# Graph attention layer followed by a shared and top-two routed expert FFN

A Trainium2 kernel in raw Bass, and a series of changes to it. Each change is traced through the code, then its result is given.

The kernel normalises 16 tiles of 128 rows and builds values and queries with float32r products split into high and low parts. It then runs masked attention with a row maximum, a second normalisation and a router that picks two of eight experts per token. Rows go through `x2row` to `tokens`, and Pool scatters routed copies to `slots`. The expert phase takes one tile at a time through `e_x`: the first 16 tiles use the shared expert, the later ones use the routed experts up to a count held in `table`, and Pool adds each result `y` into `acc`. Each engine runs its own instruction stream, ordered against the others by named semaphores, and SP finally copies `acc` to `out`.

## The inputs

The reference program's inputs, by name, type and shape:

~~~text
x: float32 [2048, 512]
adj: float32 [2048, 2048]
L0_gnn_W_q: float32 [512, 512]
L0_gnn_b_q: float32 [512]
L0_gnn_W_k: float32 [512, 512]
L0_gnn_b_k: float32 [512]
L0_gnn_W_v: float32 [512, 512]
L0_gnn_b_v: float32 [512]
L0_ffn_Wr: float32 [512, 8]
L0_ffn_Wg_s: float32 [512, 1024]
L0_ffn_Wu_s: float32 [512, 1024]
L0_ffn_Wd_s: float32 [1024, 512]
L0_ffn_Wg: float32 [8, 512, 1024]
L0_ffn_Wu: float32 [8, 512, 1024]
L0_ffn_Wd: float32 [8, 1024, 512]
~~~

## The kernel

This version passes the check below. Parts that the changes do not touch are left out, as marked.

~~~python
from contextlib import ExitStack
import concourse.bass as bass
from concourse import mybir
F32 = mybir.dt.float32
F32R = mybir.dt.float32r
I32 = mybir.dt.int32
U32 = mybir.dt.uint32
ALU = mybir.AluOpType
ACT = mybir.ActivationFunctionType
AX = mybir.AxisListType.X
P = 128
LN_EPS = 1e-5
MASKED = -10000.0
def gnn_moe(nc, x, adj, w_q, b_q, w_k, b_k, w_v, b_v, w_r, wg_s, wu_s, wd_s, wg, wu, wd, out):
    T, D = x.shape
    E, _, F = wg.shape
    NT = T // P
    DC = D // P
    FC = F // P
    KB = T // 512
    KG = T // 512
    SCALE = 1.0 / float(D) ** 0.5
    STAGES = E + 1
    MAX_TILES = NT + 2 * T // P + E
    SLOT_TILES = MAX_TILES + 2
    ROW = D + 2
    assert D == 512 and F == 1024 and E == 8 and NT == 16
    acc = nc.dram_tensor("acc", [T + P, D], F32, kind="Internal").ap()
    tokens = nc.dram_tensor("tokens", [T, ROW], F32, kind="Internal").ap()
    slots = nc.dram_tensor("slots", [(SLOT_TILES - NT) * P, ROW], F32, kind="Internal").ap()
    with ExitStack() as ctx:
        BASE = 16512
        def at(name, offset, shape, dtype=F32):
            return nc.alloc_sbuf_tensor_at(name, shape, dtype, offset=BASE + offset)
        K = 1024
        ctx.enter_context(nc.sbuf_tensor("arena", [P, 207 * K], mybir.dt.uint8))
        xnT = {"h": at("xnT_h", 0, [P, DC, T], F32R), "l": at("xnT_l", 32 * K, [P, DC, T], F32R)}
        v = {"h": at("v_h", 64 * K, [P, NT, D], F32R), "l": at("v_l", 96 * K, [P, NT, D], F32R)}
        A = {"h": at("A_h", 128 * K, [P, DC, D], F32R), "l": at("A_l", 136 * K, [P, DC, D], F32R)}
# ... lines 40 to 75 left out
        def keep(name, shape, dtype=F32):
            n = 4
            for k in shape[1:]:
                n *= k
            t = at(name, small[0], shape, dtype)
            small[0] += -(-n // 32) * 32
            assert small[0] <= 207 * K
            return t
# ... lines 84 to 136 left out
        bank = [ctx.enter_context(nc.psum_tensor(f"bank{n}", [P, 512], F32)) for n in range(8)]
        sems = {}
        def sem(name):
            if name not in sems:
                sems[name] = ctx.enter_context(nc.semaphore(name))
            return sems[name]
        def wait(eng, name, value):
            if isinstance(value, int) and value <= 0:
                return
            eng.wait_ge(sem(name), value)
        def apart(eng):
            eng.wait_ge(sem("consts"), 1)
        def rows(a, t):
            return a[bass.ds(t * P, P), :]
        PASSES = (("h", "h"), ("h", "l"), ("l", "h"))
        def product(pe, o, lhs, rhs, chunks, first=True, last=True):
            n = 0
            for c in chunks:
                for a, b in PASSES:
                    n += 1
                    mm = pe.matmul(o, lhs(a, c), rhs(b, c), start=first and n == 1,
                                   stop=last and n == 3 * len(chunks))
            return mm
        block = ctx.enter_context(nc.Block())
        SPLIT_GU = 2 * DC
        SPLIT_DN = 4
        UNPLACED = 2
        EARLY = 12
        def queries_follow(j, b, nxt):
            return nxt and b == 0 and (not isinstance(j, int) or j + 1 < NT // 2)
        @block.sync
        def _(sp):
# ... lines 169 to 175 left out
            def load_x(t, b):
                sp.dma_start(x_t[:, b, :], rows(x, t)).then_inc(sem(f"x_in{b}"), 16)
            load_x(0, 0)
            load_x(1, 1)
            with sp.Fori(1, NT // 2) as j:
                for b in range(2):
                    wait(sp, "ln1_done", 2 * j + b - 1)
# ... lines 183 to 186 left out
            def attention_step(i, b, after):
                if not isinstance(i, int) or i < NT - 1:
                    wait(sp, "scored", 4 * i + 4)
                    sp.dma_start(adj_t[:], rows(adj, i + 1)).then_inc(sem("adj_in"), 16)
                if not isinstance(i, int) or i < NT:
                    wait(sp, "x1_done", i - 1)
                    sp.dma_start(x_t[:, b, :], rows(x, i)).then_inc(sem(f"xr_in{b}"), 16)
                if after:
# ... lines 195 to 197 left out
                    wait(sp, "x2meta", i)
                    sp.dma_start(rows(tokens, i - 1), x2row[:]).then_inc(sem("x2_out"), 16)
            attention_step(0, 0, False)
            attention_step(1, 1, True)
            with sp.Fori(1, NT // 2 - 1) as j:
                attention_step(2 * j, 0, True)
                attention_step(2 * j + 1, 1, True)
            attention_step(NT - 2, 0, True)
            attention_step(NT - 1, 1, True)
            wait(sp, "scores", 4 * NT)
            for m, w in enumerate((wg_s, wu_s)):
                sp.dma_start(gu_raw[0][m][:], w.rearrange("(c p) f -> p c f", p=P)).then_inc(sem("gu_in"), 16)
            attention_step(NT, 0, True)
            wait(sp, "ranked", NT)
            wait(sp, "x1_out", 16 * NT)
            wait(sp, "x2_out", 16 * NT)
            sp.wait_ge(sem("pad_out"), 16 * (SLOT_TILES - NT + 1))
            sp.dma_start(dn_raw[:], wd_s.rearrange("(c p) d -> p c d", p=P)).then_inc(sem("dn_in"), 16)
            sp.dma_start(e_x[:], rows(tokens, 0)).then_inc(sem("e_x_in"), 16)
            def load_send(t, k):
                sp.dma_start(send[:, k, :], rows(tokens, t)).then_inc(sem(f"send_in{k}"), 16)
            for k in range(4):
                load_send(k // 2, k)
            with sp.Fori(1, NT // 2) as j:
                for k in range(4):
                    sp.wait_ge(sem(f"sent{k}"), j * 16)
# ... lines 224 to 227 left out
            def load_gate_up(e, s):
                for m, w in enumerate((wg, wu)):
                    sp.dma_start(gu_raw[s][m][:], w[bass.ds(e, 1), :, :].rearrange("e (c p) f -> p (e c) f", p=P)).then_inc(sem("gu_in"), 16)
            def load_down(e):
                wait(sp, "dn_l", SPLIT_DN * (e + 1))
                sp.dma_start(dn_raw[:], wd[bass.ds(e, 1), :, :].rearrange("e (c p) d -> p (e c) d", p=P)).then_inc(sem("dn_in"), 16)
            load_gate_up(0, 1)
# ... lines 235 to 237 left out
            load_down(1)
            with sp.Fori(1, E // 2) as j:
                for s in range(2):
                    e = 2 * j + s
                    end = sp.value_load(table[0:1, bass.ds(e, 1)], min_val=NT, max_val=MAX_TILES)
                    wait(sp, "up_done", end)
                    load_gate_up(e, 1 - s)
                    load_down(e)
            n_tiles = sp.value_load(table[0:1, E + 1:E + 2], min_val=NT, max_val=MAX_TILES)
            wait(sp, "e_x_in", n_tiles * 16 + 32)
            wait(sp, "added", n_tiles * 16)
            half = T // 2
            sp.dma_start(out[0:half, :], acc[0:half, :]).then_inc(sem("out"), 16)
            sp.dma_start(out[half:T, :], acc[half:T, :]).then_inc(sem("out"), 16)
            sp.wait_ge(sem("out"), 32)
        @block.gpsimd
        def _(pool):
            pool.memset(ident[:], 0.0).then_inc(sem("pz"), 1)
            pool.memset(before[:], 1.0).then_inc(sem("pz"), 1)
            pool.memset(ones[:], 1.0).then_inc(sem("consts"), 1)
            pool.memset(neg_half[:], -0.5).then_inc(sem("consts"), 1)
            pool.memset(base[:], 0.0).then_inc(sem("consts"), 1)
            pool.iota(iota8[:], pattern=[[1, E]], base=0, channel_multiplier=0,
                      allow_small_or_imprecise_dtypes=True).then_inc(sem("consts"), 1)
            pool.iota(tok[:], pattern=[[P, NT]], base=0, channel_multiplier=1).then_inc(sem("tok"), 1)
            pool.wait_ge(sem("pz"), 2)
            pool.affine_select(out=ident[:], in_=ident[:], compare_op=ALU.not_equal, fill=1.0, base=0,
                               pattern=[[-1, P]], channel_multiplier=1).then_inc(sem("consts"), 1)
            pool.affine_select(out=before[:], in_=before[:], compare_op=ALU.is_gt, fill=0.0, base=0,
                               pattern=[[1, P]], channel_multiplier=-1).then_inc(sem("consts"), 1)
            pool.memset(padrow[:, 0:D + 1], 0.0).then_inc(sem("pad"), 1)
            pool.iota(padrow[:, D + 1:ROW].bitcast(I32), pattern=[[0, 1]], base=T, channel_multiplier=1).then_inc(sem("pad"), 1)
            def power(n):
                wait(pool, "var", n)
                pool.tensor_tensor(rstd[:], var_e[:], neg_half[:], ALU.pow).then_inc(sem("rstd"), 1)
            with pool.Fori(0, NT // 2) as j:
                for b in range(2):
                    t = 2 * j + b
                    power(t + 1)
                    pool.wait_ge(sem("xT1_l"), t + 1)
                    pool.tensor_copy(xnT["l"][:, :, bass.ds(t * P, P)],
                                     xT1["l"][:, b, :, :].bitcast(F32)).then_inc(sem("xnT_l"), 1)
            pool.wait_ge(sem("pad"), 2)
            pool.dma_start(acc[T:T + P, :], padrow[:, 0:D]).then_inc(sem("pad_out"), 16)
            with pool.Fori(0, SLOT_TILES - NT) as t:
                pool.dma_start(rows(slots, t), padrow[:]).then_inc(sem("pad_out"), 16)
            pool.wait_ge(sem("tok"), 1)
            with pool.Fori(0, NT) as t:
                wait(pool, "x2_out", t * 16)
                apart(pool)
                pool.memset(x2row[:, D:D + 1], 1.0).then_inc(sem("x2meta0"), 1)
                pool.wait_ge(sem("x2meta0"), t + 1)
                pool.tensor_copy(x2row[:, D + 1:ROW].bitcast(I32), tok[:, bass.ds(t, 1)]).then_inc(sem("x2meta"), 1)
                power(NT + t + 1)
            def add(g):
                pool.wait_ge(sem("y_done"), g + 1)
                apart(pool)
                pool.indirect_dma_start(acc, bass.IndirectOffsetOnAxis(ap=meta[:, 1:2].bitcast(I32), axis=0),
                                        y[:], None, compute_op=ALU.add).then_inc(sem("added"), 16)
                pool.wait_ge(sem("added"), g * 16 + 16)
            pool.wait_ge(sem("pad_out"), 16 * (SLOT_TILES - NT + 1))
            with pool.Fori(0, UNPLACED) as g:
                add(g)
            pool.wait_ge(sem("table"), 1)
            with pool.Fori(0, NT // 2) as j:
                add(j + UNPLACED)
                for k in range(4):
                    n = 4 * j + k
                    t = 2 * j + k // 2
                    pool.wait_ge(sem(f"send_in{k}"), j * 16 + 16)
                    pool.tensor_copy(send[:, k, D:D + 1], routes[:, bass.ds(t, 1), 2 * E + 2 + k % 2]).then_inc(sem("addressed"), 1)
                    pool.tensor_copy(idx[:, k:k + 1], pos_i[:, k % 2, bass.ds(t, 1)]).then_inc(sem("addressed"), 1)
                    pool.wait_ge(sem("addressed"), 2 * n + 2)
                    apart(pool)
                    pool.indirect_dma_start(slots, bass.IndirectOffsetOnAxis(ap=idx[:, k:k + 1], axis=0),
                                            send[:, k, :], None).then_inc(sem(f"sent{k}"), 16)
            n_tiles = pool.value_load(table[0:1, E + 1:E + 2], min_val=NT, max_val=MAX_TILES)
            with pool.Fori(NT // 2 + UNPLACED, n_tiles) as g:
                add(g)
        @block.tensor
        def _(pe):
            pe.wait_ge(sem("consts"), 6)
            pe.wait_ge(sem("in_wv"), 16)
            for c in range(DC):
# ... lines 322 to 340 left out
            pe.wait_ge(sem("c2_done"), 2)
            def before_attention(t, b, this, prev):
                if this:
                    wait(pe, "ln1_done", t + 1)
                    wait(pe, "xT1_l", t - 1)
                    for c in range(DC):
                        mm = pe.transpose(bank[b][:, c * P:(c + 1) * P], xn[:, b, c * P:(c + 1) * P], ident[:])
                    mm.then_inc(sem("xn_turned"), 1)
                if prev:
                    wait(pe, "xT1_l", t)
                    wait(pe, "v_f_done", t - 2)
                    product(pe, bank[3 - b][:], lambda a, c: xT1[a][:, 1 - b, c, :],
                            lambda b_, c: wvT[b_][:, c, :], range(DC)).then_inc(sem("v_ps"), 1)
                    wait(pe, "sq_done", t - 2)
                    for n in range(2 * DC):
                        mm = pe.matmul(bank[5 - b][:, 0:2], xT1["hl"[n // DC]][:, 1 - b, n % DC, :],
                                       c2[:, n % DC, :], start=n == 0, stop=n == 2 * DC - 1)
                    mm.then_inc(sem("sq_ps"), 1)
            before_attention(0, 0, True, False)
            before_attention(1, 1, True, True)
            with pe.Fori(1, NT // 2) as j:
                before_attention(2 * j, 0, True, True)
                before_attention(2 * j + 1, 1, True, True)
            before_attention(NT, 0, False, True)
            def queries(j, half):
                for c in range(2):
                    m = 2 * half + c
                    mm = product(pe, bank[7][:, c * 256:(c + 1) * 256], lambda a, d: A[a][:, d, m * P:(m + 1) * P],
                                 lambda b, d: xnT[b][:, d, bass.ds(j * 256, 256)], range(DC))
                mm.then_inc(sem("y_ps"), 1)
            def scores(i, b, n):
                wait(pe, "scored", 4 * (i - 1) + n + 1)
                product(pe, bank[n][:], lambda a, c: yT[a][:, c, b * P:(b + 1) * P],
                        lambda b_, c: xnT[b_][:, c, n * 512:(n + 1) * 512], range(DC)).then_inc(sem("scores"), 1)
            def turn(i, b, g):
                wait(pe, "exp_done", i + 1)
                wait(pe, "pT_l", 4 * i + g - 1)
                for c in range(4):
                    k = 4 * g + c
                    mm = pe.transpose(bank[4 + g % 2][:, c * P:(c + 1) * P], sc[:, b, k * P:(k + 1) * P], ident[:])
                mm.then_inc(sem("p_turned"), 1)
            def attend(i, g):
                wait(pe, "pT_l", 4 * i + g + 1)
                if g == 0:
                    wait(pe, "relu_done", i)
                product(pe, bank[6][:], lambda a, c: pT[a][:, g % 2, c * P:(c + 1) * P],
                        lambda b, c: v[b][:, 4 * g + c, :], range(4), first=g == 0, last=g == 3
                        ).then_inc(sem("attended"), 1)
            def attention_step(j, b, this=True, nxt=True, prev=True):
                i = 2 * j + b
                if nxt:
# ... lines 392 to 398 left out
                if prev:
                    wait(pe, "x2_done", i)
                    wait(pe, "ranked", i - 1)
                    for c in range(DC):
                        mm = pe.transpose(bank[7][:, c * P:(c + 1) * P], x2row[:, c * P:(c + 1) * P], ident[:])
                    mm.then_inc(sem("x2_turned"), 1)
                if nxt:
# ... lines 406 to 429 left out
                if prev:
# ... lines 431 to 434 left out
                    pe.matmul(bank[7][:, 0:E], before[:], both[:], start=True, stop=True)
                    pe.matmul(bank[7][:, E:2 * E], ones[:], both[:], start=True, stop=True).then_inc(sem("counted"), 1)
            pe.wait_ge(sem("xnT_h"), NT)
            pe.wait_ge(sem("xnT_l"), NT)
# ... lines 439 to 454 left out
            def turn_rows(g):
                wait(pe, "e_x_in", g * 16 + 16)
                wait(pe, "e_xT_l", g)
                for c in range(DC):
                    mm = pe.transpose(bank[7][:, c * P:(c + 1) * P], e_x[:, c * P:(c + 1) * P], ident[:])
                mm.then_inc(sem("x_turned"), 1)
            def expert_tile(g, s):
                def project(m, f, read):
                    wait(pe, read, g)
                    n = 2 * f + m
                    return product(pe, bank[n][:], lambda a, c: e_xT[a][:, c, :],
                                   lambda b, c: (gu_h if b == "h" else gu_l)[s][m][:, c, f * 512:(f + 1) * 512], range(DC))
                def turn_hidden(f):
                    wait(pe, f"hid{f}", g + 1)
                    wait(pe, f"hT_l{f}", g)
                    for c in range(4):
                        mm = pe.transpose(bank[4 + f][:, c * P:(c + 1) * P], hid[:, f, c * P:(c + 1) * P], ident[:])
                    mm.then_inc(sem(f"h_turned{f}"), 1)
                def down(chunks):
                    return product(pe, bank[6][:], lambda a, c: hT[a][:, c, :],
                                   lambda b, c: (dn_h if b == "h" else dn_l)[:, c, :], chunks,
                                   first=chunks[0] == 0, last=chunks[-1] == FC - 1)
                wait(pe, "e_xT_l", g + 1)
                project(0, 0, "silu0").then_inc(sem("gate0"), 1)
                project(1, 0, "hid0").then_inc(sem("up0"), 1)
                project(0, 1, "silu1").then_inc(sem("gate1"), 1)
                turn_hidden(0)
                project(1, 1, "hid1").then_inc(sem("up_done"), 1)
                wait(pe, "hT_l0", g + 1)
                wait(pe, "y_done", g)
                down(range(0, 2))
                turn_hidden(1)
                down(range(2, 4))
                turn_rows(g + 1)
                wait(pe, "hT_l1", g + 1)
                down(range(4, FC)).then_inc(sem("down_done"), 1)
            turn_rows(0)
            pe.wait_ge(sem("gu_l"), SPLIT_GU)
            pe.wait_ge(sem("dn_l"), SPLIT_DN)
            with pe.Fori(0, NT) as g:
                expert_tile(g, 0)
            pe.wait_ge(sem("table"), 1)
            with pe.Fori(0, E // 2) as j:
                for k in range(2):
                    e = 2 * j + k
                    first = pe.value_load(table[0:1, bass.ds(e + 1, 1)], min_val=NT, max_val=MAX_TILES)
                    end = pe.value_load(table[0:1, bass.ds(e + 2, 1)], min_val=NT, max_val=MAX_TILES)
                    pe.wait_ge(sem("gu_l"), e * SPLIT_GU + 2 * SPLIT_GU)
                    pe.wait_ge(sem("dn_l"), e * SPLIT_DN + 2 * SPLIT_DN)
                    with pe.Fori(first, end) as g:
                        expert_tile(g, 1 - k)
        @block.scalar
        def _(act):
            def copy(o, i, scale=None):
                return act.activation(o, i, ACT.Copy) if scale is None else act.activation(o, i, ACT.Copy, scale=scale)
            act.wait_ge(sem("in_wk"), 16)
            copy(wk["h"][:], wk_raw[:]).then_inc(sem("wqk_h"), 1)
            act.wait_ge(sem("in_wq"), 16)
# ... lines 513 to 520 left out
            act.wait_ge(sem("wqk_l"), 2)
            def before_attention(t, b, this, prev):
                if this:
                    wait(act, "xn_turned", t + 1)
                    wait(act, "sq_ps", t - 1)
                    wait(act, "xnT_h", t - 1)
                    wait(act, "xT1_l", t - 1)
                    copy(xT1["h"][:, b, :, :], bank[b][:].rearrange("p (c q) -> p c q", c=DC)).then_inc(sem("xT1_h"), 1)
                    wait(act, "xT1_h", t + 1)
                    copy(xnT["h"][:, :, bass.ds(t * P, P)], xT1["h"][:, b, :, :].bitcast(F32)).then_inc(sem("xnT_h"), 1)
                if prev:
                    wait(act, "v_f_done", t)
                    copy(v["h"][:, bass.ds(t - 1, 1), :], v_f[:, 1 - b:2 - b, :]).then_inc(sem("v_h"), 1)
            before_attention(0, 0, True, False)
            before_attention(1, 1, True, True)
            with act.Fori(1, NT // 2) as j:
                before_attention(2 * j, 0, True, True)
                before_attention(2 * j + 1, 1, True, True)
            before_attention(NT, 0, False, True)
            def queries(n, half):
                wait(act, "yT_f", n + 1)
                copy(yT["h"][:, 2 * half:2 * half + 2, :], y_f[:]).then_inc(sem("yT_h"), 1)
            def probabilities(i, b):
                wait(act, "nmx_done", i + 1)
                act.activation(sc[:, b, :], sc[:, b, :], ACT.Exp, bias=nmx[:, b:b + 1],
                               accum_out=den[:, b:b + 1]).then_inc(sem("exp_done"), 1)
            def group(i, g):
                n = 4 * i + g
                wait(act, "p_turned", n + 1)
                wait(act, "attended", n - 1)
                wait(act, "pT_l", n - 1)
                copy(pT["h"][:, g % 2, :], bank[4 + g % 2][:]).then_inc(sem("pT_h"), 1)
            def attention_step(j, b, this=True, nxt=True, prev=True):
                i = 2 * j + b
                if prev:
# ... lines 556 to 594 left out
            def split_gate_up(stage, s):
                wait(act, "gu_in", stage * 32 + 32)
                for m in range(2):
                    for c in range(DC):
                        copy(gu_h[s][m][:, c, :], gu_raw[s][m][:, c, :]).then_inc(sem("gu_h"), 1)
            def split_down(stage, first):
                wait(act, "dn_in", stage * 16 + 16)
                wait(act, "down_done", first)
                for c in range(SPLIT_DN):
                    k = FC // SPLIT_DN
                    copy(dn_h[:, c * k:(c + 1) * k, :], dn_raw[:, c * k:(c + 1) * k, :]).then_inc(sem("dn_h"), 1)
            def turned_rows(g):
                wait(act, "x_turned", g + 1)
                wait(act, "up_done", g)
                wait(act, "e_xT_l", g)
                copy(e_xT["h"][:], bank[7][:].rearrange("p (c q) -> p c q", c=DC)).then_inc(sem("e_xT_h"), 1)
            def expert_tile(g, source, row):
                for f in range(2):
                    wait(act, f"gate{f}", g + 1)
                    wait(act, f"hid{f}", g)
                    act.activation(sil[:, f, :], bank[2 * f][:], ACT.Silu).then_inc(sem(f"silu{f}"), 1)
                for f in range(2):
                    wait(act, f"h_turned{f}", g + 1)
                    wait(act, "down_done", g)
                    wait(act, f"hT_l{f}", g)
                    copy(hT["h"][:, 4 * f:4 * f + 4, :], bank[4 + f][:].rearrange("p (c q) -> p c q", c=4)
                         ).then_inc(sem(f"hT_h{f}"), 1)
                turned_rows(g + 1)
                wait(act, "meta_next", g + 2)
                act.dma_start(e_x[:], rows(source, row)).then_inc(sem("e_x_in"), 16)
                wait(act, "down_done", g + 1)
                wait(act, "meta", g + 1)
                wait(act, "added", g * 16)
                copy(y[:], bank[6][:], scale=meta[:, 0:1]).then_inc(sem("y_done"), 1)
            split_gate_up(0, 0)
            split_down(0, 0)
            turned_rows(0)
            wait(act, "meta_next", 1)
            act.dma_start(e_x[:], rows(tokens, 1)).then_inc(sem("e_x_in"), 16)
            with act.Fori(0, EARLY) as g:
                expert_tile(g, tokens, g + 2)
            split_gate_up(1, 1)
            with act.Fori(EARLY, NT - 2) as g:
                expert_tile(g, tokens, g + 2)
            for k in range(4):
                act.wait_ge(sem(f"sent{k}"), NT // 2 * 16)
            expert_tile(NT - 2, slots, 0)
            expert_tile(NT - 1, slots, 1)
            act.wait_ge(sem("table"), 1)
            with act.Fori(0, E // 2) as j:
                for k in range(2):
                    e = 2 * j + k
# ... lines 647 to 649 left out
                    split_down(e + 1, first)
                    with act.Fori(first, end) as g:
                        expert_tile(g, slots, g + 2 - NT)
                        with act.If(g == when):
                            split_gate_up(e + 2, k)
        @block.vector
        def _(dve):
            def minus(o, a, b):
                return dve.tensor_tensor(o, a, b.bitcast(F32), ALU.subtract)
            dve.wait_ge(sem("consts"), 6)
            dve.wait_ge(sem("in_b"), 32)
            for c in range(DC):
# ... lines 662 to 673 left out
            dve.wait_ge(sem("c1_done"), 2 * DC + 1)
            dve.tensor_copy(c2[:, :, 0], c2_raw[:]).then_inc(sem("c2_done"), 1)
            dve.wait_ge(sem("c2_done"), 1)
            minus(c2[:, :, 1], c2_raw[:], c2[:, :, 0]).then_inc(sem("c2_done"), 1)
            for c in range(DC):
                dve.wait_ge(sem("A_h"), c + 1)
                minus(A["l"][:, c, :], bank[c][:], A["h"][:, c, :]).then_inc(sem("A_done"), 1)
            def statistics(a, n):
                dve.bn_stats(stat[:], a).then_inc(sem("stat"), 1)
                dve.wait_ge(sem("stat"), n)
                apart(dve)
                dve.bn_aggr(mv[:], stat[:]).then_inc(sem("mean_var"), 1)
                dve.wait_ge(sem("mean_var"), n)
                dve.tensor_scalar(var_e[:], mv[:, 1:2], LN_EPS, None, ALU.add).then_inc(sem("var"), 1)
                dve.wait_ge(sem("rstd"), n)
            dve.wait_ge(sem("in_bv"), 16)
            def before_attention(t, b, this, prev, j):
                if this:
                    dve.wait_ge(sem(f"x_in{b}"), j * 16 + 16)
                    wait(dve, "xn_turned", t - 1)
                    statistics(x_t[:, b, :], t + 1)
                    dve.tensor_scalar(xn[:, b, :], x_t[:, b, :], mv[:, 0:1], rstd[:, 0:1], ALU.subtract,
                                      ALU.mult).then_inc(sem("ln1_done"), 1)
                    wait(dve, "xT1_h", t + 1)
                    wait(dve, "xnT_l", t - 1)
                    wait(dve, "sq_ps", t - 1)
                    minus(xT1["l"][:, b, :, :], bank[b][:].rearrange("p (c q) -> p c q", c=DC),
                          xT1["h"][:, b, :, :]).then_inc(sem("xT1_l"), 1)
                if prev:
                    wait(dve, "v_ps", t)
                    wait(dve, "v_h", t - 2)
                    wait(dve, "v_l", t - 2)
                    dve.tensor_tensor(v_f[:, 1 - b, :], bank[3 - b][:], bv_row[:], ALU.add).then_inc(sem("v_f_done"), 1)
                    wait(dve, "sq_ps", t)
                    wait(dve, "sq_done", t - 1)
                    dve.tensor_reduce(tsum[:], bank[5 - b][:, 0:2], AX, ALU.add).then_inc(sem("sq_sum"), 1)
                    wait(dve, "sq_sum", t)
                    dve.tensor_scalar(s_q[:, bass.ds(t - 1, 1)], tsum[:], bb[:, 0:1], SCALE, ALU.add,
                                      ALU.mult).then_inc(sem("sq_done"), 1)
                    wait(dve, "v_h", t)
                    minus(v["l"][:, bass.ds(t - 1, 1), :], v_f[:, 1 - b:2 - b, :],
                          v["h"][:, bass.ds(t - 1, 1), :]).then_inc(sem("v_l"), 1)
            before_attention(0, 0, True, False, 0)
            before_attention(1, 1, True, True, 0)
            with dve.Fori(1, NT // 2) as j:
                before_attention(2 * j, 0, True, True, j)
                before_attention(2 * j + 1, 1, True, True, j)
            before_attention(NT, 0, False, True, NT // 2)
            def queries(n, half):
                wait(dve, "y_ps", n + 1)
                wait(dve, "yT_h", n)
                wait(dve, "yT_l", n)
                for c in range(2):
                    m = 2 * half + c
                    ins = dve.tensor_scalar(y_f[:, c, :], bank[7][:, c * 256:(c + 1) * 256], c1[:, m:m + 1], SCALE,
                                            ALU.add, ALU.mult)
                ins.then_inc(sem("yT_f"), 1)
                wait(dve, "yT_h", n + 1)
                minus(yT["l"][:, 2 * half:2 * half + 2, :], y_f[:], yT["h"][:, 2 * half:2 * half + 2, :]).then_inc(sem("yT_l"), 1)
            def mask(i, b, n):
                wait(dve, "scores", 4 * i + n + 1)
                if n == 0:
                    wait(dve, "adj_in", i * 16 + 16)
                    wait(dve, "p_turned", 4 * (i - 1))
                dve.scalar_tensor_tensor(out=sc[:, b, n * 512:(n + 1) * 512], in0=bank[n][:], scalar=s_q[:, bass.ds(i, 1)],
                                         in1=adj_t[:, n * 512:(n + 1) * 512], op0=ALU.add, op1=ALU.mult
                                         ).then_inc(sem("scored"), 1)
            def fill_zeros(i, b, n):
                part = sc[:, b, n * 512:(n + 1) * 512]
                wait(dve, "scored", 4 * i + n + 1)
                wait(dve, "filled", 4 * i + n)
                dve.tensor_scalar(fill[:], part, 0.0, MASKED, ALU.is_equal, ALU.mult).then_inc(sem("zeros"), 1)
                wait(dve, "zeros", 4 * i + n + 1)
                if n == 0:
                    wait(dve, "nmx_done", i)
                apart(dve)
                dve.tensor_tensor_reduce(out=part, in0=part, in1=fill[:], scale=1.0, scalar=-3.0e38, op0=ALU.add,
                                         op1=ALU.max, accum_out=mx4[:, n:n + 1]).then_inc(sem("filled"), 1)
            def row_max(i, b):
                wait(dve, "filled", 4 * i + 4)
                wait(dve, "exp_done", i - 1)
                dve.tensor_reduce(nmx[:, b:b + 1], mx4[:], AX, ALU.max, negate=True).then_inc(sem("nmx_done"), 1)
            def group(i, g):
                n = 4 * i + g
                wait(dve, "pT_h", n + 1)
                minus(pT["l"][:, g % 2, :], bank[4 + g % 2][:], pT["h"][:, g % 2, :]).then_inc(sem("pT_l"), 1)
            ROUTER = 15
            def attention_step(j, b, this=True, nxt=True, prev=True):
                i = 2 * j + b
                if prev:
# ... lines 764 to 770 left out
                    statistics(x1[:], NT + i)
                    wait(dve, "x2_out", 16 * (i - 1))
                    wait(dve, "x2_turned", i - 1)
                    dve.tensor_scalar(x2row[:, 0:D], x1[:], mv[:, 0:1], rstd[:, 0:1], ALU.subtract,
                                      ALU.mult).then_inc(sem("x2_done"), 1)
                if nxt:
# ... lines 777 to 786 left out
                if prev:
                    wait(dve, "logits", i)
                    dve.tensor_copy(lg[:], bank[7][:, 0:E]).then_inc(sem("logits_read"), 1)
                    wait(dve, "logits_read", i)
                    dve.tensor_reduce(nlm[:], lg[:], AX, ALU.max, negate=True).then_inc(sem("nlm_done"), 1)
                if nxt:
                    mask(i + 1, 1 - b, 3)
                    fill_zeros(i + 1, 1 - b, 3)
                ahead = queries_follow(j, b, nxt)
                if ahead:
                    queries(2 * j + 2, 0)
                at_start = (i - 1) * ROUTER
                steps = [0]
                def then(ins):
                    steps[0] += 1
                    ins.then_inc(sem("routing"), 1)
                    dve.wait_ge(sem("routing"), at_start + steps[0])
                    apart(dve)
                if prev:
                    wait(dve, "lex_done", i)
                    then(dve.reciprocal(lrs[:], lsum[:]))
                    then(dve.tensor_scalar(rw[:], lex[:], lrs[:, 0:1], None, ALU.mult))
                    then(dve.max(top[:], rw[:]))
                    then(dve.max_index(topi[:], top[:], rw[:]))
                    dve.tensor_tensor(tdiff[:], top[:, 1:2], top[:, 0:1], ALU.subtract).then_inc(sem("tdiff_done"), 1)
                    then(dve.tensor_copy(topf[:], topi[:, 0:2]))
                    for k in range(2):
# ... lines 814 to 828 left out
                if prev:
# ... lines 830 to 837 left out
                    dve.tensor_copy(rsel[:], rank[:]).then_inc(sem("ranked"), 1)
                    assert steps[0] == ROUTER
            queries(0, 0)
            queries(1, 1)
# ... lines 842 to 846 left out
            attention_step(0, 1)
            with dve.Fori(1, NT // 2 - 1) as j:
                attention_step(j, 0)
                attention_step(j, 1)
# ... lines 851 to 853 left out
            def split_gate_up(stage, s):
                for m in range(2):
                    for c in range(DC):
                        wait(dve, "gu_h", stage * SPLIT_GU + m * DC + c + 1)
                        minus(gu_l[s][m][:, c, :], gu_raw[s][m][:, c, :], gu_h[s][m][:, c, :]).then_inc(sem("gu_l"), 1)
            def split_down(stage):
                for c in range(SPLIT_DN):
                    k = FC // SPLIT_DN
                    wait(dve, "dn_h", stage * SPLIT_DN + c + 1)
                    minus(dn_l[:, c * k:(c + 1) * k, :], dn_raw[:, c * k:(c + 1) * k, :],
                          dn_h[:, c * k:(c + 1) * k, :]).then_inc(sem("dn_l"), 1)
            def turned_rows(g):
                wait(dve, "e_x_in", g * 16 + 16)
                wait(dve, "meta", g)
                dve.tensor_copy(meta_next[:].bitcast(I32), e_x[:, D:ROW].bitcast(I32)).then_inc(sem("meta_next"), 1)
                wait(dve, "e_xT_h", g + 1)
                minus(e_xT["l"][:], bank[7][:].rearrange("p (c q) -> p c q", c=DC), e_xT["h"][:]).then_inc(sem("e_xT_l"), 1)
            def expert_tile(g):
                for f in range(2):
                    wait(dve, f"silu{f}", g + 1)
                    wait(dve, "up0" if f == 0 else "up_done", g + 1)
                    wait(dve, f"h_turned{f}", g)
                    dve.tensor_tensor(hid[:, f, :], bank[2 * f + 1][:], sil[:, f, :], ALU.mult).then_inc(sem(f"hid{f}"), 1)
                    if f == 0:
                        wait(dve, "added", g * 16)
                        wait(dve, "y_done", g)
                        wait(dve, "meta_next", g + 1)
                        dve.tensor_copy(meta[:].bitcast(I32), meta_next[:].bitcast(I32)).then_inc(sem("meta"), 1)
                    if f == 0:
                        hidden(g, 0)
                hidden(g, 1)
                turned_rows(g + 1)
            def hidden(g, f):
                wait(dve, f"hT_h{f}", g + 1)
                minus(hT["l"][:, 4 * f:4 * f + 4, :], bank[4 + f][:].rearrange("p (c q) -> p c q", c=4),
                      hT["h"][:, 4 * f:4 * f + 4, :]).then_inc(sem(f"hT_l{f}"), 1)
            chain = [0]
            def then(ins):
                chain[0] += 1
                ins.then_inc(sem("placing"), 1)
                dve.wait_ge(sem("placing"), chain[0])
            def place_picks():
                then(dve.tensor_scalar(tiles_f[:], base[:], float(P - 1), None, ALU.add))
                then(dve.tensor_copy(cnt_i[:], tiles_f[:]))
                then(dve.tensor_scalar(tiles_i[:], cnt_i[:], P.bit_length() - 1, None, ALU.arith_shift_right))
                then(dve.tensor_scalar(tiles_f[:], tiles_i[:], 1.0, None, ALU.max))
                then(dve.memset(bnd[:, 0:1], 0.0))
                then(dve.memset(bnd[:, 1:2], float(NT)))
                for e in range(E):
                    then(dve.tensor_tensor(bnd[:, e + 2:e + 3], bnd[:, e + 1:e + 2], tiles_f[:, e:e + 1], ALU.add))
                then(dve.tensor_scalar(cut[:, 0, :], bnd[:, 0:E + 1], 1.0, None, ALU.add))
                then(dve.tensor_scalar(cut[:, 1, :], bnd[:, 1:E + 2], -1.0, None, ALU.add))
                then(dve.tensor_tensor(cut[:, 0, :], cut[:, 0, :], cut[:, 1, :], ALU.min))
                then(dve.memset(cut[:, 0, E:E + 1], 0.0))
                then(dve.tensor_copy(table[:, 0:E + 2], bnd[:]))
                then(dve.tensor_copy(table[:, 16:16 + E], cut[:, 0, 1:E + 1]))
                then(dve.tensor_scalar(off[:], bnd[:, 1:E + 1], float(P), -float(P * NT), ALU.mult, ALU.add))
                for k in range(2):
                    for e in range(E):
                        then(dve.tensor_scalar(place[:, :, e], routes[:, :, k * E + e], off[:, e:e + 1], None, ALU.mult))
                    then(dve.tensor_reduce(where[:], place[:], AX, ALU.add))
                    then(dve.tensor_tensor(wherek[:], where[:], routes[:, :, 2 * E + k], ALU.add))
                    then(dve.tensor_copy(pos_i[:, k, :], wherek[:]))
                dve.tensor_copy(bnd[:, 0:1], bnd[:, 0:1]).then_inc(sem("table"), 1)
            split_gate_up(0, 0)
            split_down(0)
            turned_rows(0)
            with dve.Fori(0, UNPLACED) as g:
                expert_tile(g)
            place_picks()
            with dve.Fori(UNPLACED, EARLY) as g:
                expert_tile(g)
            split_gate_up(1, 1)
            with dve.Fori(EARLY, NT) as g:
                expert_tile(g)
            with dve.Fori(0, E // 2) as j:
                for k in range(2):
                    e = 2 * j + k
# ... lines 932 to 934 left out
                    split_down(e + 1)
                    with dve.Fori(first, end) as g:
                        expert_tile(g)
                        with dve.If(g == when):
                            split_gate_up(e + 2, k)
_INS = ['x', 'adj', 'L0_gnn_W_q', 'L0_gnn_b_q', 'L0_gnn_W_k', 'L0_gnn_b_k', 'L0_gnn_W_v', 'L0_gnn_b_v',
        'L0_ffn_Wr', 'L0_ffn_Wg_s', 'L0_ffn_Wu_s', 'L0_ffn_Wd_s', 'L0_ffn_Wg', 'L0_ffn_Wu', 'L0_ffn_Wd']
_OUTS = [((2048, 512), 'float32')]
def kernel(**inputs):
# ... lines 944 to 949 left out
    for name in _INS:
        a = _np.ascontiguousarray(inputs[name])
        arrays[f"in_{name}_dram"] = a
        args.append(nc.dram_tensor(f"in_{name}_dram", a.shape, _mybir.dt.from_np(a.dtype), kind="ExternalInput").ap())
    for i, (shape, dtype) in enumerate(_OUTS):
        dt = _mybir.dt.from_np(_np.dtype(dtype))
        args.append(nc.dram_tensor(f"out_{i}_dram", shape, dt, kind="ExternalOutput").ap())
# ... lines 957 to 961 left out
~~~

## The check

Each version is built for the chip and then run in the instruction-level simulator with its race detector on. The run must end, and the outputs must be finite and agree with the reference within bounds. A version can fail by a data race (a PSUM bank conflict among them), a semaphore race, a deadlock, NaN or inf, wrong values, a read of memory that it has not written, or a refusal by the build. The simulator fills memory that was never written with NaN and refuses most reads of bytes that still belong to an earlier tile.

## Change 1, to the kernel above

~~~diff
--- before.py
+++ after.py
@@ -244,12 +244,12 @@
                     load_gate_up(e, 1 - s)
                     load_down(e)
             n_tiles = sp.value_load(table[0:1, E + 1:E + 2], min_val=NT, max_val=MAX_TILES)
-            wait(sp, "e_x_in", n_tiles * 16 + 32)
             wait(sp, "added", n_tiles * 16)
             half = T // 2
             sp.dma_start(out[0:half, :], acc[0:half, :]).then_inc(sem("out"), 16)
             sp.dma_start(out[half:T, :], acc[half:T, :]).then_inc(sem("out"), 16)
             sp.wait_ge(sem("out"), 32)
+            sp.wait_ge(sem("pad_out"), 16 * (SLOT_TILES - NT + 1))
         @block.gpsimd
         def _(pool):
             pool.memset(ident[:], 0.0).then_inc(sem("pz"), 1)
@@ -284,7 +284,6 @@
             pool.wait_ge(sem("tok"), 1)
             with pool.Fori(0, NT) as t:
                 wait(pool, "x2_out", t * 16)
-                apart(pool)
                 pool.memset(x2row[:, D:D + 1], 1.0).then_inc(sem("x2meta0"), 1)
                 pool.wait_ge(sem("x2meta0"), t + 1)
                 pool.tensor_copy(x2row[:, D + 1:ROW].bitcast(I32), tok[:, bass.ds(t, 1)]).then_inc(sem("x2meta"), 1)
~~~

The change drops SP's final wait on `e_x_in`, adds a wait on `pad_out` after the output copies, and removes `apart(pool)` ahead of the `x2row` memset in the token loop. Two things are to be checked: whether every load into `e_x` is waited for before the kernel ends, and whether the memset of `x2row[:, D:D + 1]` is held until `x2_out` reaches `t * 16`.

SP loads `e_x` once from `rows(tokens, 0)`. The Scalar engine loads it once before its tile loops and once in every `expert_tile`, so there are `n_tiles + 2` loads and `e_x_in` ends at `16 * n_tiles + 32`. The highest waits of the Tensor engine's `turn_rows(g + 1)` and the Vector engine's `turned_rows(g + 1)` come at `g = n_tiles - 1` and ask for `16 * n_tiles + 16`.

SP still waits on `added`, which follows the last `y_done`. The Scalar engine issues its last load before that copy and then waits only on `down_done`, `meta` and `added`. The Trainium skill's page "DMA: Bandwidth & Descriptors" says that only the full count means that a DMA's data has landed. The added `pad_out` wait concerns other DMAs.

At the memset, `t` is a loop register, so `wait(pool, "x2_out", t * 16)` is emitted directly before it and holds it. The last 16 increments of `e_x_in` remain unordered with the program's end; the values in `out` do not depend on that row.

Verdict: it fails with a semaphore race.

Result: the version failed with a semaphore race.

~~~text
SemaphoreRace: The program ends on core 0 but no engine of the core is ordered after these semaphore increments. Wait for each on core 0 before the program ends (a plain Pool drain also waits for Pool's own DMAs):
  semaphore $124 e_x_in: Activation (I-3174) (incremented it to 864)
~~~

## Change 2, to the kernel above

~~~diff
--- before.py
+++ after.py
@@ -144,8 +144,10 @@
             if isinstance(value, int) and value <= 0:
                 return
             eng.wait_ge(sem(name), value)
-        def apart(eng):
-            eng.wait_ge(sem("consts"), 1)
+        def wait_apart(eng, name, value):
+            wait(eng, name, value)
+            if not isinstance(value, int):
+                eng.sem_inc(sem(f"waits_{eng.engine.name}"), 1)
         def rows(a, t):
             return a[bass.ds(t * P, P), :]
         PASSES = (("h", "h"), ("h", "l"), ("l", "h"))
@@ -283,15 +285,13 @@
                 pool.dma_start(rows(slots, t), padrow[:]).then_inc(sem("pad_out"), 16)
             pool.wait_ge(sem("tok"), 1)
             with pool.Fori(0, NT) as t:
-                wait(pool, "x2_out", t * 16)
-                apart(pool)
+                wait_apart(pool, "x2_out", t * 16)
                 pool.memset(x2row[:, D:D + 1], 1.0).then_inc(sem("x2meta0"), 1)
                 pool.wait_ge(sem("x2meta0"), t + 1)
                 pool.tensor_copy(x2row[:, D + 1:ROW].bitcast(I32), tok[:, bass.ds(t, 1)]).then_inc(sem("x2meta"), 1)
                 power(NT + t + 1)
             def add(g):
                 pool.wait_ge(sem("y_done"), g + 1)
-                apart(pool)
                 pool.indirect_dma_start(acc, bass.IndirectOffsetOnAxis(ap=meta[:, 1:2].bitcast(I32), axis=0),
                                         y[:], None, compute_op=ALU.add).then_inc(sem("added"), 16)
                 pool.wait_ge(sem("added"), g * 16 + 16)
@@ -307,8 +307,7 @@
                     pool.wait_ge(sem(f"send_in{k}"), j * 16 + 16)
                     pool.tensor_copy(send[:, k, D:D + 1], routes[:, bass.ds(t, 1), 2 * E + 2 + k % 2]).then_inc(sem("addressed"), 1)
                     pool.tensor_copy(idx[:, k:k + 1], pos_i[:, k % 2, bass.ds(t, 1)]).then_inc(sem("addressed"), 1)
-                    pool.wait_ge(sem("addressed"), 2 * n + 2)
-                    apart(pool)
+                    wait_apart(pool, "addressed", 2 * n + 2)
                     pool.indirect_dma_start(slots, bass.IndirectOffsetOnAxis(ap=idx[:, k:k + 1], axis=0),
                                             send[:, k, :], None).then_inc(sem(f"sent{k}"), 16)
             n_tiles = pool.value_load(table[0:1, E + 1:E + 2], min_val=NT, max_val=MAX_TILES)
@@ -499,8 +498,8 @@
                     e = 2 * j + k
                     first = pe.value_load(table[0:1, bass.ds(e + 1, 1)], min_val=NT, max_val=MAX_TILES)
                     end = pe.value_load(table[0:1, bass.ds(e + 2, 1)], min_val=NT, max_val=MAX_TILES)
-                    pe.wait_ge(sem("gu_l"), e * SPLIT_GU + 2 * SPLIT_GU)
-                    pe.wait_ge(sem("dn_l"), e * SPLIT_DN + 2 * SPLIT_DN)
+                    wait_apart(pe, "gu_l", e * SPLIT_GU + 2 * SPLIT_GU)
+                    wait_apart(pe, "dn_l", e * SPLIT_DN + 2 * SPLIT_DN)
                     with pe.Fori(first, end) as g:
                         expert_tile(g, 1 - k)
         @block.scalar
@@ -680,8 +679,7 @@
                 minus(A["l"][:, c, :], bank[c][:], A["h"][:, c, :]).then_inc(sem("A_done"), 1)
             def statistics(a, n):
                 dve.bn_stats(stat[:], a).then_inc(sem("stat"), 1)
-                dve.wait_ge(sem("stat"), n)
-                apart(dve)
+                wait_apart(dve, "stat", n)
                 dve.bn_aggr(mv[:], stat[:]).then_inc(sem("mean_var"), 1)
                 dve.wait_ge(sem("mean_var"), n)
                 dve.tensor_scalar(var_e[:], mv[:, 1:2], LN_EPS, None, ALU.add).then_inc(sem("var"), 1)
@@ -743,10 +741,9 @@
                 wait(dve, "scored", 4 * i + n + 1)
                 wait(dve, "filled", 4 * i + n)
                 dve.tensor_scalar(fill[:], part, 0.0, MASKED, ALU.is_equal, ALU.mult).then_inc(sem("zeros"), 1)
-                wait(dve, "zeros", 4 * i + n + 1)
                 if n == 0:
                     wait(dve, "nmx_done", i)
-                apart(dve)
+                wait_apart(dve, "zeros", 4 * i + n + 1)
                 dve.tensor_tensor_reduce(out=part, in0=part, in1=fill[:], scale=1.0, scalar=-3.0e38, op0=ALU.add,
                                          op1=ALU.max, accum_out=mx4[:, n:n + 1]).then_inc(sem("filled"), 1)
             def row_max(i, b):
@@ -800,8 +797,7 @@
                 def then(ins):
                     steps[0] += 1
                     ins.then_inc(sem("routing"), 1)
-                    dve.wait_ge(sem("routing"), at_start + steps[0])
-                    apart(dve)
+                    wait_apart(dve, "routing", at_start + steps[0])
                 if prev:
                     wait(dve, "lex_done", i)
                     then(dve.reciprocal(lrs[:], lsum[:]))
~~~

The change replaces `apart` with `wait_apart`, which follows a register-valued wait with a `sem_inc` on a per-engine semaphore, and leaves `add` with a bare wait on `y_done`. Two things are to be checked: whether `indirect_dma_start` in `add` is held until `y_done` reaches `g + 1`, and whether `tensor_tensor_reduce` in `fill_zeros` is still ordered after `zeros` and `nmx_done`.

In `add`, `g` comes from a `Fori`, and `pool.wait_ge(sem("y_done"), g + 1)` now stands directly before `indirect_dma_start`. The Scalar engine raises `y_done` when its copy into `y` completes, and that copy first waits for `meta` at `g + 1`. The Trainium skill's DMA page says that a DMA's semaphore wait happens on the issuing sequencer before dispatch. The scatter therefore reads a finished `y` and `meta`, with or without `apart`, which asked only for `consts` at 1.

In `fill_zeros`, the `tensor_scalar` into `fill` raises `zeros`. For `n == 0` the Vector engine then waits for `nmx_done` at `i`, and for every `n` it waits for `zeros` at `4 * i + n + 1`. The two waits have swapped places, but no signalling instruction lies between them, and both precede `tensor_tensor_reduce`. The value for `zeros` is never below 1, so `wait` does not skip it. The `sem_inc` adds no condition: `fill` is complete, and the previous reader of `mx4` is done, before the reduce starts.

Verdict: it passes the check.

Result: the version passed the check.

## Change 3, to the kernel above

~~~diff
--- before.py
+++ after.py
@@ -244,7 +244,6 @@
                     load_gate_up(e, 1 - s)
                     load_down(e)
             n_tiles = sp.value_load(table[0:1, E + 1:E + 2], min_val=NT, max_val=MAX_TILES)
-            wait(sp, "e_x_in", n_tiles * 16 + 32)
             wait(sp, "added", n_tiles * 16)
             half = T // 2
             sp.dma_start(out[0:half, :], acc[0:half, :]).then_inc(sem("out"), 16)
@@ -284,14 +283,12 @@
             pool.wait_ge(sem("tok"), 1)
             with pool.Fori(0, NT) as t:
                 wait(pool, "x2_out", t * 16)
-                apart(pool)
                 pool.memset(x2row[:, D:D + 1], 1.0).then_inc(sem("x2meta0"), 1)
                 pool.wait_ge(sem("x2meta0"), t + 1)
                 pool.tensor_copy(x2row[:, D + 1:ROW].bitcast(I32), tok[:, bass.ds(t, 1)]).then_inc(sem("x2meta"), 1)
                 power(NT + t + 1)
             def add(g):
                 pool.wait_ge(sem("y_done"), g + 1)
-                apart(pool)
                 pool.indirect_dma_start(acc, bass.IndirectOffsetOnAxis(ap=meta[:, 1:2].bitcast(I32), axis=0),
                                         y[:], None, compute_op=ALU.add).then_inc(sem("added"), 16)
                 pool.wait_ge(sem("added"), g * 16 + 16)
@@ -308,7 +305,6 @@
                     pool.tensor_copy(send[:, k, D:D + 1], routes[:, bass.ds(t, 1), 2 * E + 2 + k % 2]).then_inc(sem("addressed"), 1)
                     pool.tensor_copy(idx[:, k:k + 1], pos_i[:, k % 2, bass.ds(t, 1)]).then_inc(sem("addressed"), 1)
                     pool.wait_ge(sem("addressed"), 2 * n + 2)
-                    apart(pool)
                     pool.indirect_dma_start(slots, bass.IndirectOffsetOnAxis(ap=idx[:, k:k + 1], axis=0),
                                             send[:, k, :], None).then_inc(sem(f"sent{k}"), 16)
             n_tiles = pool.value_load(table[0:1, E + 1:E + 2], min_val=NT, max_val=MAX_TILES)
@@ -681,7 +677,6 @@
             def statistics(a, n):
                 dve.bn_stats(stat[:], a).then_inc(sem("stat"), 1)
                 dve.wait_ge(sem("stat"), n)
-                apart(dve)
                 dve.bn_aggr(mv[:], stat[:]).then_inc(sem("mean_var"), 1)
                 dve.wait_ge(sem("mean_var"), n)
                 dve.tensor_scalar(var_e[:], mv[:, 1:2], LN_EPS, None, ALU.add).then_inc(sem("var"), 1)
@@ -746,7 +741,6 @@
                 wait(dve, "zeros", 4 * i + n + 1)
                 if n == 0:
                     wait(dve, "nmx_done", i)
-                apart(dve)
                 dve.tensor_tensor_reduce(out=part, in0=part, in1=fill[:], scale=1.0, scalar=-3.0e38, op0=ALU.add,
                                          op1=ALU.max, accum_out=mx4[:, n:n + 1]).then_inc(sem("filled"), 1)
             def row_max(i, b):
@@ -801,7 +795,6 @@
                     steps[0] += 1
                     ins.then_inc(sem("routing"), 1)
                     dve.wait_ge(sem("routing"), at_start + steps[0])
-                    apart(dve)
                 if prev:
                     wait(dve, "lex_done", i)
                     then(dve.reciprocal(lrs[:], lsum[:]))
~~~

The change removes every call of `apart` on the Pool and Vector engines and drops SP's final wait on `e_x_in`. Two things are to be checked: whether each instruction that followed `apart` is still held by the waits that now directly precede it, and whether every load into `e_x` is waited for before the kernel ends.

Each removed `apart` had a wait of its own in front of it. The `x2row` memset keeps `x2_out` at `t * 16`, `add` keeps `y_done` at `g + 1`, the scatter keeps `addressed` at `2 * n + 2`, and `bn_aggr` keeps `stat` at `n`. The reduce keeps `zeros`, with `nmx_done` for `n == 0`, and the router chain keeps `routing`. `apart` asked for `consts` at 1, while the Vector engine waits for 6 at its start. These instructions stay held.

For `e_x` there is one load by SP, one by the Scalar engine ahead of its loops, and one per `expert_tile`. That makes `n_tiles + 2` loads of 16 increments. At `g = n_tiles - 1`, `turn_rows(g + 1)` and `turned_rows(g + 1)` wait for only `16 * n_tiles + 16`.

The final tile still executes `act.dma_start(e_x[:], rows(source, row))`. Its later `y_done`, and so `added`, marks the copy into `y`, not this load. The final 16 increments of `e_x_in` have no engine ordered after them at the end. The contents of `out` do not depend on that row.

Verdict: it fails with a semaphore race.

Result: the version failed with a semaphore race.

~~~text
SemaphoreRace: The program ends on core 0 but no engine of the core is ordered after these semaphore increments. Wait for each on core 0 before the program ends (a plain Pool drain also waits for Pool's own DMAs):
  semaphore $124 e_x_in: Activation (I-3166) (incremented it to 864)
~~~

## Change 4, on top of change 2

~~~diff
--- before.py
+++ after.py
@@ -284,14 +284,16 @@
             with pool.Fori(0, SLOT_TILES - NT) as t:
                 pool.dma_start(rows(slots, t), padrow[:]).then_inc(sem("pad_out"), 16)
             pool.wait_ge(sem("tok"), 1)
-            with pool.Fori(0, NT) as t:
-                wait_apart(pool, "x2_out", t * 16)
-                pool.memset(x2row[:, D:D + 1], 1.0).then_inc(sem("x2meta0"), 1)
-                pool.wait_ge(sem("x2meta0"), t + 1)
+            pool.memset(x2row[:, D:D + 1], 1.0).then_inc(sem("x2_weight"), 1)
+            def label(t):
+                wait(pool, "x2_out", t * 16)
                 pool.tensor_copy(x2row[:, D + 1:ROW].bitcast(I32), tok[:, bass.ds(t, 1)]).then_inc(sem("x2meta"), 1)
                 power(NT + t + 1)
+            label(0)
+            with pool.Fori(1, NT) as t:
+                label(t)
             def add(g):
-                pool.wait_ge(sem("y_done"), g + 1)
+                wait_apart(pool, "y_done", g + 1)
                 pool.indirect_dma_start(acc, bass.IndirectOffsetOnAxis(ap=meta[:, 1:2].bitcast(I32), axis=0),
                                         y[:], None, compute_op=ALU.add).then_inc(sem("added"), 16)
                 pool.wait_ge(sem("added"), g * 16 + 16)
@@ -357,7 +359,9 @@
                     mm.then_inc(sem("sq_ps"), 1)
             before_attention(0, 0, True, False)
             before_attention(1, 1, True, True)
-            with pe.Fori(1, NT // 2) as j:
+            before_attention(2, 0, True, True)
+            before_attention(3, 1, True, True)
+            with pe.Fori(2, NT // 2) as j:
                 before_attention(2 * j, 0, True, True)
                 before_attention(2 * j + 1, 1, True, True)
             before_attention(NT, 0, False, True)
@@ -490,7 +494,8 @@
             turn_rows(0)
             pe.wait_ge(sem("gu_l"), SPLIT_GU)
             pe.wait_ge(sem("dn_l"), SPLIT_DN)
-            with pe.Fori(0, NT) as g:
+            expert_tile(0, 0)
+            with pe.Fori(1, NT) as g:
                 expert_tile(g, 0)
             pe.wait_ge(sem("table"), 1)
             with pe.Fori(0, E // 2) as j:
@@ -532,7 +537,9 @@
                     copy(v["h"][:, bass.ds(t - 1, 1), :], v_f[:, 1 - b:2 - b, :]).then_inc(sem("v_h"), 1)
             before_attention(0, 0, True, False)
             before_attention(1, 1, True, True)
-            with act.Fori(1, NT // 2) as j:
+            before_attention(2, 0, True, True)
+            before_attention(3, 1, True, True)
+            with act.Fori(2, NT // 2) as j:
                 before_attention(2 * j, 0, True, True)
                 before_attention(2 * j + 1, 1, True, True)
             before_attention(NT, 0, False, True)
@@ -630,7 +637,8 @@
             turned_rows(0)
             wait(act, "meta_next", 1)
             act.dma_start(e_x[:], rows(tokens, 1)).then_inc(sem("e_x_in"), 16)
-            with act.Fori(0, EARLY) as g:
+            expert_tile(0, tokens, 2)
+            with act.Fori(1, EARLY) as g:
                 expert_tile(g, tokens, g + 2)
             split_gate_up(1, 1)
             with act.Fori(EARLY, NT - 2) as g:
@@ -713,7 +721,9 @@
                           v["h"][:, bass.ds(t - 1, 1), :]).then_inc(sem("v_l"), 1)
             before_attention(0, 0, True, False, 0)
             before_attention(1, 1, True, True, 0)
-            with dve.Fori(1, NT // 2) as j:
+            before_attention(2, 0, True, True, 1)
+            before_attention(3, 1, True, True, 1)
+            with dve.Fori(2, NT // 2) as j:
                 before_attention(2 * j, 0, True, True, j)
                 before_attention(2 * j + 1, 1, True, True, j)
             before_attention(NT, 0, False, True, NT // 2)
@@ -914,7 +924,7 @@
             split_gate_up(0, 0)
             split_down(0)
             turned_rows(0)
-            with dve.Fori(0, UNPLACED) as g:
+            for g in range(UNPLACED):
                 expert_tile(g)
             place_picks()
             with dve.Fori(UNPLACED, EARLY) as g:
~~~

The change writes the weight column of `x2row` once before the token loop, uses `wait_apart` in `add`, and peels the first iterations of several loops. Two things are to be checked: whether the single memset of `x2row[:, D:D + 1]` is complete before SP stores the row to `tokens`, and whether the peeled iterations keep every semaphore count and buffer index of the loops they replace.

The memset of `x2row[:, D:D + 1]` is followed on Pool by the `tensor_copy` of `label(0)`, whose completion raises `x2meta` to 1. Both cover the same partitions. The Trainium skill's "GPSIMD Engine Reference" says that a core starts the next instruction when it has finished its share, and that completion needs all eight cores. SP stores row 0 after `wait(sp, "x2meta", i)` with `i = 1`, so the memset is complete. Later labels write `x2row[:, D + 1:ROW]` and the Vector engine writes `x2row[:, 0:D]`, leaving the weight alone.

The peeled `before_attention(2, 0, ...)` and `(3, 1, ...)` are the two calls of `j = 1`, with the same `b`, and the Vector engine passes `j` as 1. The loops resume at 2. Tensor calls `expert_tile` for 0 and then 1 to 15. Scalar peels tile 0 with row `0 + 2`. Vector runs 0 and 1 in Python and resumes at `UNPLACED`. With integers, `wait` skips only values of 0 or less, which hold already, so every count that an engine waits for and every index is kept.

Verdict: it passes the check.

Result: the version passed the check.

## Change 5, on top of change 2

~~~diff
--- before.py
+++ after.py
@@ -246,7 +246,6 @@
                     load_gate_up(e, 1 - s)
                     load_down(e)
             n_tiles = sp.value_load(table[0:1, E + 1:E + 2], min_val=NT, max_val=MAX_TILES)
-            wait(sp, "e_x_in", n_tiles * 16 + 32)
             wait(sp, "added", n_tiles * 16)
             half = T // 2
             sp.dma_start(out[0:half, :], acc[0:half, :]).then_inc(sem("out"), 16)
@@ -291,7 +290,7 @@
                 pool.tensor_copy(x2row[:, D + 1:ROW].bitcast(I32), tok[:, bass.ds(t, 1)]).then_inc(sem("x2meta"), 1)
                 power(NT + t + 1)
             def add(g):
-                pool.wait_ge(sem("y_done"), g + 1)
+                wait_apart(pool, "y_done", g + 1)
                 pool.indirect_dma_start(acc, bass.IndirectOffsetOnAxis(ap=meta[:, 1:2].bitcast(I32), axis=0),
                                         y[:], None, compute_op=ALU.add).then_inc(sem("added"), 16)
                 pool.wait_ge(sem("added"), g * 16 + 16)
~~~

The change drops SP's final wait on `e_x_in` and turns the wait on `y_done` in `add` into a `wait_apart`. Two things are to be checked: whether the last load that the Scalar engine issues into `e_x` is waited for before the kernel ends, and whether `indirect_dma_start` in `add` reads `y` and `meta` only after `y_done` reaches `g + 1`.

The Scalar engine issues `act.dma_start(e_x[:], rows(tokens, 1))` before its loops and another load in every `expert_tile`, and SP issues the load of `rows(tokens, 0)`. The `n_tiles + 2` loads take `e_x_in` to `16 * n_tiles + 32`. In the last tile, `g = n_tiles - 1`, both `turn_rows(g + 1)` on the Tensor engine and `turned_rows(g + 1)` on the Vector engine ask for `16 * n_tiles + 16`, one load short.

After issuing that last load, the Scalar engine waits for `down_done`, `meta` and `added`, then raises `y_done` from its copy into `y`. SP's remaining wait on `added` follows that copy and the scatter, neither of which waits for the load to land.

In `add`, `g` is a register, so `wait_apart` emits the wait for `g + 1` and a `sem_inc` before the DMA. The copy behind `y_done` itself waited for `meta` at `g + 1`, so both operands are ready. The program still ends unordered after the last 16 increments of `e_x_in`, though `out` does not depend on the row loaded.

Verdict: it fails with a semaphore race.

Result: the version failed with a semaphore race.

~~~text
SemaphoreRace: The program ends on core 0 but no engine of the core is ordered after these semaphore increments. Wait for each on core 0 before the program ends (a plain Pool drain also waits for Pool's own DMAs):
  semaphore $124 e_x_in: Activation (I-3178) (incremented it to 864)
~~~

## Change 6, on top of change 4

~~~diff
--- before.py
+++ after.py
@@ -284,14 +284,12 @@
             with pool.Fori(0, SLOT_TILES - NT) as t:
                 pool.dma_start(rows(slots, t), padrow[:]).then_inc(sem("pad_out"), 16)
             pool.wait_ge(sem("tok"), 1)
-            pool.memset(x2row[:, D:D + 1], 1.0).then_inc(sem("x2_weight"), 1)
-            def label(t):
-                wait(pool, "x2_out", t * 16)
+            with pool.Fori(0, NT) as t:
+                wait_apart(pool, "x2_out", t * 16)
+                pool.memset(x2row[:, D:D + 1], 1.0).then_inc(sem("x2meta0"), 1)
+                pool.wait_ge(sem("x2meta0"), t + 1)
                 pool.tensor_copy(x2row[:, D + 1:ROW].bitcast(I32), tok[:, bass.ds(t, 1)]).then_inc(sem("x2meta"), 1)
                 power(NT + t + 1)
-            label(0)
-            with pool.Fori(1, NT) as t:
-                label(t)
             def add(g):
                 wait_apart(pool, "y_done", g + 1)
                 pool.indirect_dma_start(acc, bass.IndirectOffsetOnAxis(ap=meta[:, 1:2].bitcast(I32), axis=0),
@@ -494,8 +492,7 @@
             turn_rows(0)
             pe.wait_ge(sem("gu_l"), SPLIT_GU)
             pe.wait_ge(sem("dn_l"), SPLIT_DN)
-            expert_tile(0, 0)
-            with pe.Fori(1, NT) as g:
+            with pe.Fori(0, NT) as g:
                 expert_tile(g, 0)
             pe.wait_ge(sem("table"), 1)
             with pe.Fori(0, E // 2) as j:
@@ -924,7 +921,7 @@
             split_gate_up(0, 0)
             split_down(0)
             turned_rows(0)
-            for g in range(UNPLACED):
+            with dve.Fori(0, UNPLACED) as g:
                 expert_tile(g)
             place_picks()
             with dve.Fori(UNPLACED, EARLY) as g:
~~~

The change moves the `x2row` weight memset back into the token loop with `wait_apart` and `x2meta0`, and rolls the first expert tiles on the Tensor and Vector engines back into loops. Two things are to be checked: whether each memset of `x2row[:, D:D + 1]` follows the previous row's store, and whether those loops match the Scalar engine's peeled `expert_tile(0, tokens, 2)` in every semaphore count.

In the token loop, `t` is a register, so `wait_apart(pool, "x2_out", t * 16)` emits its wait even for 0. SP stores row `i - 1` after `x2meta` reaches `i`, and each store adds 16 to `x2_out`. Row `t` cannot be stored before its label raises `x2meta` to `t + 1`, so only one store is in flight and `t * 16` means that `t` stores have landed. The memset then runs, and `x2meta0` at `t + 1` holds the label copy behind it.

The Tensor engine runs `expert_tile` for 0 to 15 in one loop. The Vector engine runs 2, 10 and 4 tiles, in the ranges 0 to 1, 2 to 11 and 12 to 15. The Scalar engine runs tile 0 alone, then 11, then 2, then `NT - 2` and `NT - 1`. Each covers 16 tiles in order. Scalar's tile 0 waits for `gate0` at 1 and raises `silu0` to 1, which Vector awaits at `g + 1 = 1`. Its load takes row 2, equal to `g + 2`. Every count agrees.

Verdict: it passes the check.

Result: the version passed the check.

## Change 7, on top of change 2

~~~diff
--- before.py
+++ after.py
@@ -291,7 +291,7 @@
                 pool.tensor_copy(x2row[:, D + 1:ROW].bitcast(I32), tok[:, bass.ds(t, 1)]).then_inc(sem("x2meta"), 1)
                 power(NT + t + 1)
             def add(g):
-                pool.wait_ge(sem("y_done"), g + 1)
+                wait_apart(pool, "y_done", g + 1)
                 pool.indirect_dma_start(acc, bass.IndirectOffsetOnAxis(ap=meta[:, 1:2].bitcast(I32), axis=0),
                                         y[:], None, compute_op=ALU.add).then_inc(sem("added"), 16)
                 pool.wait_ge(sem("added"), g * 16 + 16)
@@ -532,7 +532,9 @@
                     copy(v["h"][:, bass.ds(t - 1, 1), :], v_f[:, 1 - b:2 - b, :]).then_inc(sem("v_h"), 1)
             before_attention(0, 0, True, False)
             before_attention(1, 1, True, True)
-            with act.Fori(1, NT // 2) as j:
+            before_attention(2, 0, True, True)
+            before_attention(3, 1, True, True)
+            with act.Fori(2, NT // 2) as j:
                 before_attention(2 * j, 0, True, True)
                 before_attention(2 * j + 1, 1, True, True)
             before_attention(NT, 0, False, True)
~~~

The change turns the wait on `y_done` in `add` into a `wait_apart` and peels tiles 2 and 3 of `before_attention` out of the Scalar engine's loop. Two things are to be checked: whether the peeled calls wait for and signal the counts that the unpeeled Tensor and Vector loops use, and whether `indirect_dma_start` in `add` is held until `y_done` reaches `g + 1`.

For `t = 2` the Scalar engine waits for `xn_turned` at 3, `sq_ps`, `xnT_h` and `xT1_l` at 1, `xT1_h` at 3 and `v_f_done` at 2. For `t = 3` each value is one higher. All are positive, so `wait` drops none. The Tensor and Vector loops at `j = 1` handle the same tiles with the same `b`: Tensor raises `xn_turned` to 3 and 4, and Vector waits for `xT1_h` at 3 and 4 and `v_h` at 2 and 3.

The Scalar loop then starts at `j = 2`, which is tile 4, and adds 12 tiles. With tiles 0 to 3 this makes 16 increments of `xT1_h` and `xnT_h`, and the closing call with `NT` makes the sixteenth of `v_h`. The peeled calls keep the counts exactly.

In `add`, `g + 1` is a register value, so `wait_apart` emits the `y_done` wait, then `sem_inc`, then reaches `indirect_dma_start`. `y_done` comes from the copy into `y`, which waited for `meta` at `g + 1`. The scatter is issued only with both ready.

Verdict: it passes the check.

Result: the version passed the check.
